# A change to a kernel

A Trainium2 kernel in raw Bass. Each change is traced through the code before it is run; then its result is given, and at the end why.

## The inputs

From the reference program:

~~~python
kernel_name = 'mk_gnn_resnorm_d4_gnn_r16_0a25a1'
~~~

The reference program's inputs, by name, type and shape:

~~~text
x: float32 [3125, 256]
src: int32 [53125]
dst: int32 [53125]
edge_type_3: int32 [53125]
edge_type_8: int32 [53125]
edge_weight: float32 [53125]
node_type_4: int32 [3125]
L0_gnn_W: float32 [256, 256]
L0_gnn_M: float32 [256, 256]
L1_gnn_W0: float32 [256, 256]
L1_gnn_al0: float32 [4, 64]
L1_gnn_ar0: float32 [4, 64]
L1_gnn_b0: float32 [256]
L1_gnn_W1: float32 [256, 256]
L1_gnn_al1: float32 [4, 64]
L1_gnn_ar1: float32 [4, 64]
L1_gnn_b1: float32 [256]
L2_gnn_W_Q: float32 [3, 4, 8, 32, 32]
L2_gnn_W_K: float32 [3, 4, 8, 32, 32]
L2_gnn_W_V: float32 [3, 4, 8, 32, 32]
L2_gnn_W_E: float32 [3, 3, 8, 32, 32]
L2_gnn_mu: float32 [3, 8, 3]
L2_gnn_Wo: float32 [3, 256, 256]
L2_gnn_bo: float32 [3, 256]
L2_gnn_ln1_g: float32 [3, 256]
L2_gnn_ln1_b: float32 [3, 256]
L2_gnn_ln2_g: float32 [3, 256]
L2_gnn_ln2_b: float32 [3, 256]
L2_gnn_w1: float32 [3, 256, 1024]
L2_gnn_b1: float32 [3, 1024]
L2_gnn_w2: float32 [3, 1024, 256]
L2_gnn_b2: float32 [3, 256]
L2_gnn_out_g: float32 [256]
L2_gnn_out_b: float32 [256]
L3_gnn_weight: float32 [8, 8192]
~~~

## The kernel

This version passes the check below. Parts that the changes do not touch are left out, as marked.

~~~python
from collections import namedtuple
from contextlib import ExitStack, contextmanager
import numpy as np
import concourse.bass as bass
from concourse import mybir
F32 = mybir.dt.float32
BF16 = mybir.dt.bfloat16
I32 = mybir.dt.int32
ALU = mybir.AluOpType
ACT = mybir.ActivationFunctionType
AX = mybir.AxisListType
P = 128
N = 3125
D = 256
# ... lines 15 to 49 left out
class Link:
    def __init__(self, eng, sem, idle=None):
        self.idle = idle
        self.eng, self.sem, self.base, self.n, self.i, self.per = eng, sem, 0, 0, None, 0
    def do(self, ins):
        ins.then_inc(self.sem, 1)
        self.n += 1
        return self.n
    def wait(self, at=None):
        v = self.base + (self.n if at is None else at)
        self.eng.wait_ge(self.sem, v if self.i is None else self.i * self.per + v)
# ... lines 61 to 74 left out
def build(nc, io):
    out = io["out"]
# ... lines 77 to 104 left out
    H = keep("H", [P, T, D])
# ... lines 106 to 108 left out
    def stage():
        with nc.cleanup_on_exit():
            with ExitStack() as st:
                class S:
# ... lines 113 to 116 left out
                    def sem(self, name):
                        return nc.alloc_semaphore(nc.make_name(name, True))
# ... lines 119 to 126 left out
    def bc(ap, axis, n):
# ... lines 128 to 130 left out
        return v.to_broadcast(shape)
    with stage() as s:
        s_c, s_z, s_i = s.sem("c"), s.sem("z"), s.sem("i")
# ... lines 134 to 153 left out
    with ExitStack() as sorting:
# ... lines 155 to 159 left out
        with stage() as s:
# ... lines 161 to 166 left out
            s_in, s_p, s_r, s_v, s_t, s_pad, s_fill, s_d, s_si = (s.sem(n) for n in ("in", "p", "r", "v", "t", "pad", "fill", "d", "si"))
            most, whole = (RG - 1) * RP * EP, (EJ - 1) * EP
            with nc.Block() as blk:
                @blk.scalar
                def _(e):
                    e.wait_ge(s_fill, 2)
                    for to, name in ((rows_i[:, 2, :], "edge_type_3"), (rows_i[:, 3, :], "edge_type_8"), (rows[:, F_W, :], "edge_weight")):
                        e.dma_start(to[:, 0:(RG - 1) * EP].rearrange("p (g e) -> p g e", g=RG - 1),
                                    io[name][0:most].rearrange("(g p e) -> p g e", g=RG - 1, p=RP)).then_inc(s_in, 16)
                        e.dma_start(to[0:RP - 1, (RG - 1) * EP:RG * EP],
                                    io[name][most:whole].rearrange("(p e) -> p e", p=RP - 1)).then_inc(s_in, 16)
                        e.dma_start(to[RP - 1:RP, (RG - 1) * EP:(RG - 1) * EP + LASTCOL],
                                    io[name][whole:E].unsqueeze(0)).then_inc(s_in, 16)
                    e.wait_ge(s_in, 240)
                    e.dma_start(X[:, 0:T - 1, :], io["x"][0:(T - 1) * P, :].rearrange("(t p) d -> p t d", p=P)
                                ).then_inc(s_d, 16)
                    e.dma_start(X[0:TAIL, T - 1, :], io["x"][(T - 1) * P:N, :]).then_inc(s_d, 16)
                    e.wait_ge(s_d, 32)
                @blk.sync
                def _(e):
                    def load(to, name):
                        e.dma_start(to[:, 0:(RG - 1) * EP].rearrange("p (g e) -> p g e", g=RG - 1),
                                    io[name][0:most].rearrange("(g p e) -> p g e", g=RG - 1, p=RP)).then_inc(s_in, 16)
                        e.dma_start(to[0:RP - 1, (RG - 1) * EP:RG * EP],
                                    io[name][most:whole].rearrange("(p e) -> p e", p=RP - 1)).then_inc(s_in, 16)
                        e.dma_start(to[RP - 1:RP, (RG - 1) * EP:(RG - 1) * EP + LASTCOL],
                                    io[name][whole:E].unsqueeze(0)).then_inc(s_in, 16)
# ... lines 194 to 245 left out
        with stage() as s:
            oh = s.sb("oh", [EP, 2, SORT_J, P], BF16)
            pc = [s.ps(f"pc{k}", [P, 512]) for k in range(2)]
            s_o, s_m, s_e = (s.sem(n) for n in ("o", "m", "e"))
            with nc.Block() as blk:
# ... lines 251 to 260 left out
                def _(e):
                    def step(u, par, i):
                        e.wait_ge(s_o, u + 1)
                        e.wait_ge(s_e, u + 1)
# ... lines 265 to 271 left out
                def _(e):
                    e.sem_inc(s_e, 2)
                    def step(u, par, i):
                        e.wait_ge(s_m, u + 3)
                        nc.scalar.copy(pref[:, :, bass.ds(u * SORT_J + 1, SORT_J)],
                                       pc[par][:, 0:SORT_J * T].rearrange("p (j t) -> p t j", t=T)).then_inc(s_e, 1)
                    steps(e, NSORT, step)
        with stage() as s:
# ... lines 280 to 301 left out
            s_vp, s_up, s_tp, s_mp, s_pr, s_qt, s_qm = (s.sem(n) for n in ("vp", "up", "tp", "mp", "pr", "qt", "qm"))
            s_qp, s_qn, s_ts, s_kt = (s.sem(n) for n in ("qp", "qn", "ts", "kt"))
# ... lines 304 to 324 left out
            py = s.ps("py", [P, 512])
# ... lines 326 to 328 left out
            s_tri, s_o, s_t, s_a, s_l, s_v, s_f, s_r, s_go, s_out = (
                s.sem(n) for n in ("tri", "o", "t", "a", "l", "v", "f", "r", "go", "out"))
            s_w, s_xt, s_xe, s_py, s_pw, s_ey, s_ew, s_ti, s_tz, s_tr, s_tt, s_ab = (
                s.sem(n) for n in ("w", "xt", "xe", "py", "pw", "ey", "ew", "ti", "tz", "tr", "tt", "ab"))
            s_d = [s.sem("d0"), s.sem("d1")]
            s_yo = [s.sem("yo0"), s.sem("yo1")]
            with nc.Block() as blk:
                @blk.sync
                def _(e):
                    def load(u):
# ... lines 339 to 341 left out
                        e.dma_start(drow[:, u % 2, :, :].rearrange("p j e -> p (j e)")[:, 0:n],
                                    io["dst"][u * SORT_J * EP:u * SORT_J * EP + n].unsqueeze(0)
                                    .to_broadcast([EP, n])).then_inc(s_d[u % 2], 16)
# ... lines 345 to 349 left out
                    e.dma_start(W[:, 0, :, :], io["L0_gnn_W"].rearrange("(h p) m -> p h m", p=P)).then_inc(s_w, 16)
                    e.dma_start(W[:, 1, :, :], io["L0_gnn_M"].rearrange("(h p) m -> p h m", p=P)).then_inc(s_w, 16)
                    e.wait_ge(s_tz, 1)
                    e.dma_start(ty_i[0:T - 1, :], io["node_type_4"][0:(T - 1) * P].rearrange("(t p) -> t p", p=P)).then_inc(s_ti, 16)
                    e.dma_start(ty_i[T - 1:T, 0:TAIL], io["node_type_4"][(T - 1) * P:N].unsqueeze(0)).then_inc(s_ti, 16)
# ... lines 355 to 429 left out
                def _(e):
                    def rows(t):
                        e.wait_ge(s_pw, t + 1)
                        nc.scalar.copy(H[:, t, :] if t < T else beyond_h[:, :], pw[:, 0:D]).then_inc(s_ew, 1)
# ... lines 434 to 471 left out
                def _(e):
# ... lines 473 to 491 left out
                    for u in range(NSORT):
# ... lines 493 to 541 left out
                        e.wait_ge(s_d[u % 2], u // 2 * 16 + 16)
# ... lines 543 to 601 left out
    def attend(Qs, heads, row, at_k, idx, table, scratch, lay, plus=None):
# ... lines 603 to 616 left out
        with stage() as s:
            if dots:
                ring = s.sb("ring", [P, NEAR, (RW + 1) * W8])
                far = H[:, :, :].rearrange("p t d -> p (t d)")[:, 0:(WC - NEAR) * (RW + 1) * W8].rearrange("p (c x) -> p c x", c=WC - NEAR)
# ... lines 621 to 625 left out
            else:
                ring = s.sb("ring", [P, RW, WC, row])
# ... lines 628 to 645 left out
            if plus is not None:
                bb = s.sb("bb", [P, D])
                s_bb = s.sem("bb")
# ... lines 649 to 654 left out
            (s_go, s_oh, s_ev, s_q, s_mul, s_red, s_T1, s_Gm, s_eg, s_T5, s_fac, s_fc, s_ex, s_m, s_pp,
             s_acc, s_d, s_ma, s_ab, s_ac, s_max) = (s.sem(n) for n in (
                 "go", "oh", "ev", "q", "mul", "red", "T1", "Gm", "eg", "T5", "fac", "fc", "ex", "m", "pp",
                 "acc", "d", "ma", "ab", "ac", "max"))
            s_mp, s_df, s_gr = s.sem("mp"), s.sem("df"), s.sem("gr")
            s_g = [[s.sem(f"g{b}{q}") for q in range(NQ)] for b in range(RW)]
            s_lo = [s.sem(f"lo{k}") for k in range(LOB)]
            with nc.Block() as blk:
                @blk.sync
                def _(e):
                    if plus is not None:
                        e.dma_start(bb[:, :], plus[1].unsqueeze(0).to_broadcast([P, D])).then_inc(s_bb, 16)
                    for k in range(2 * nw - (NQ - quads(nw - 1)) // 2):
                        if k >= LOB:
                            e.wait_ge(s_q, NP // 2 * (k - LOB + 1))
                        e.dma_start(oht[:, k % LOB, :], lo_row[:, k * NHALF:(k + 1) * NHALF].to_broadcast([P, NHALF])
                                    ).then_inc(s_lo[k % LOB], 16)
                @blk.gpsimd
                def _(e):
                    for w in range(nw):
                        for q in range(quads(w)):
                            if dots and w >= RW - 1:
                                e.wait_ge(s_pp, (w + 3 - RW) * NU + QU * (q + 1))
                            elif w >= RW:
# ... lines 679 to 683 left out
                            for c in range(4 * q, 4 * q + 4):
                                nc.gpsimd.indirect_dma_start(
                                    out=one(w, c, 0, row), out_offset=None, in_=table,
# ... lines 687 to 689 left out
                def _(e):
# ... lines 691 to 740 left out
                    def agg(w, n):
# ... lines 742 to 747 left out
                        elif n % QU == 0:
# ... lines 749 to 758 left out
                    for r in range(nw + 2):
                        for kind, p in order_t:
                            if kind == "l" and r + 1 < nw:
                                tn = tiles(r + 1)
                            elif kind == "Q" and 0 < r < nw and p < quads(r):
                                qrows(r, tl, p)
                            elif kind == "h" and 0 < r < nw:
                                qhalf(r, tl, p)
                            elif kind == "n" and r + 1 < nw:
                                qhalf(r + 1, tn, p)
                            elif kind == "G" and r >= 2:
# ... lines 770 to 772 left out
                            elif kind == "C" and 0 < r <= nw:
# ... lines 774 to 835 left out
                def _(e):
                    C, M = Link(e, s_d), Link(e, s_ma)
# ... lines 838 to 871 left out
                    def residual(t):
                        if t == 0:
                            e.wait_ge(s_bb, 16)
                        nc.vector.tensor_tensor(H[:, t, :], plus[0][:, t, :], bb[:, :], ALU.add)
# ... lines 876 to 934 left out
                    for r in range(nw + 2):
                        b = r - 2
                        for kind, p in order_v:
                            if kind == "s" and r < nw:
                                dot(r, p)
                            elif kind == "R" and r < nw:
                                red(r, p)
                            elif kind == "L" and r < nw:
                                leaky(r)
                            elif kind == "B" and r < T:
                                residual(r)
                            elif kind == "D" and 0 < r <= nw:
                                (D1, D2, D3)[p - 1](r - 1)
                            elif kind == "W" and b >= 0 and p < quads(b):
                                weigh(b, 4 * p, 4 * p + (2 if dots and p == NQ - 1 else 4)).then_inc(s_m, 1)
                            elif kind == "P" and b >= 1:
                                add(b - 1, tl, p)
                            elif kind == "t" and b >= 0:
                                tl = tiles(b)
                                rescale(b, tl)
                            elif kind == "A" and b >= 0 and p < count(b):
# ... lines 956 to 962 left out
    def sum_edges(idx, table, lo_s, tile_, w_s=None, sort=None):
        with stage() as s:
# ... lines 965 to 968 left out
            s_oh, s_p, s_v, s_ab, s_rl, s_go = (s.sem(n) for n in ("oh", "p", "v", "ab", "rl", "go"))
            if sort:
# ... lines 971 to 989 left out
                (s_in, s_ip, s_t, s_tp, s_w, s_gr, s_pv, s_y, s_yp, s_r, s_l, s_b, s_lo, s_lop, s_src, s_los, s_h, s_ld, s_lp, s_kt,
                 s_pn, s_x, s_xp) = (s.sem(n) for n in (
# ... lines 992 to 999 left out
            s_g = [[s.sem(f"g{b}{k}") for k in range(BP)] for b in range(RB)]
# ... lines 1001 to 1003 left out
            with nc.Block() as blk:
# ... lines 1005 to 1054 left out
                def _(e):
                    if sort:
# ... lines 1057 to 1081 left out
                        for nw, parts, at in ((NWS, part_s, 0), (NW, part_p, part_s)):
                            e.wait_ge(s_l, 2 if at else 1)
                            for k in range(parts):
                                n = min(LW, nw - LW * k)
                                nc.tensor.matmul(pp[(at + k) % 8][:, 0:n * 2 * LH], ones_r[:, :],
                                                 row_l[:, LW * k:LW * k + n, :, :].rearrange("o w h e -> o (w h e)"), start=True, stop=True
                                                 ).then_inc(s_b, 1)
# ... lines 1089 to 1101 left out
                def _(e):
                    if sort:
                        nc.scalar.copy(acc[:, :, 0:D], H[:, :, :]).then_inc(s_h, 1)
# ... lines 1105 to 1136 left out
                def _(e):
                    if sort:
# ... lines 1139 to 1186 left out
                        def spread(a, nw, parts, at):
                            for k in range(parts):
                                n = min(LW, nw - LW * k)
                                e.wait_ge(s_b, at + k + 1)
# ... lines 1191 to 1226 left out
    KT = 5
    assert T % KT == 0 and NSORT == T + 1
    mv = keep("mv", [P, T, 2])
    WZ = D + 2 * HD
    def z_stage(first, name, Qs):
        src = X if first else H
        ok = lambda t: 0 <= t < T
        with stage() as s:
# ... lines 1235 to 1240 left out
            s_o = [s.sem(f"o{k}") for k in range(3)]
# ... lines 1242 to 1250 left out
            (s_w, s_ww, s_v, s_va, s_sq, s_rs, s_x, s_t, s_xe, s_m, s_z, s_er, s_y, s_z0, s_ez) = (s.sem(n) for n in (
                "w", "ww", "v", "va", "sq", "rs", "x", "t", "xe", "m", "z", "er", "y", "z0", "ez"))
            with nc.Block() as blk:
                @blk.sync
                def _(e):
                    e.dma_start(W[:, :, 0:D], io["L1_gnn_W" + name].rearrange("(h p) m -> p h m", p=P)).then_inc(s_w, 16)
                    for j, a in enumerate(("al", "ar")):
                        e.dma_start(ab[:, j, :], io["L1_gnn_" + a + name].rearrange("h d -> (h d)").unsqueeze(0).to_broadcast([P, D])
# ... lines 1259 to 1265 left out
                def _(e):
                    for t in range(T):
                        e.wait_ge(s_va if first else s_y, t + 1)
# ... lines 1269 to 1291 left out
                def _(e):
                    for u in range(-1, T + 4):
                        if first and ok(u):
                            e.wait_ge(s_va, u + 1)
# ... lines 1296 to 1316 left out
                def _(e):
# ... lines 1318 to 1321 left out
                    for u in range(-1, T + 2):
                        if first:
                            if ok(u):
                                L.step(nc.vector.scalar_tensor_tensor(X[:, u, :], acc[:, u, 0:D], 0.0, X[:, u, :], ALU.max, ALU.add))
                                L.step(nc.vector.bn_stats(st[:, u % 2, :], X[:, u, :]))
                                nc.vector.bn_aggr(mv[:, u, :], st[:, u % 2, :]).then_inc(s_va, 1)
                            t = u - 1
                            if ok(t):
# ... lines 1330 to 1332 left out
                                e.wait_ge(s_va, t + 1)
                                nc.vector.tensor_scalar(X[:, t, :], X[:, t, :], mv[:, t, 0:1], rs[:, t:t + 1],
                                                        ALU.subtract, ALU.mult).then_inc(s_x, 1)
                        else:
                            t = u + 1
                            if ok(t):
                                for h in range(4):
                                    c = slice(h * D // 4, (h + 1) * D // 4)
                                    last = nc.vector.scalar_tensor_tensor(Y[:, t % 3, c], acc[:, t, c], r[:, t, h:h + 1], H[:, t, c],
                                                                          ALU.mult, ALU.add)
                                last.then_inc(s_y, 1)
                            if ok(u):
                                e.wait_ge(s_ez, u + 1)
                                L.step(nc.vector.tensor_scalar(Y[:, u % 3, :], Y[:, u % 3, :], 0.0, None, ALU.max))
                                nc.vector.scalar_tensor_tensor(H[:, u, :], Z[:, u % 3, :], -1.0, Y[:, u % 3, :], ALU.add, ALU.add
# ... lines 1348 to 1361 left out
    def gnn1(src_i, lay):
        for first, name, plus in ((True, "0", (X, io["L1_gnn_b0"])), (False, "1", (H, io["L1_gnn_b1"]))):
# ... lines 1364 to 1370 left out
    HALFS = range(2)
    NR = 8
    FB = 4 * D // P
    HBANKS = [range(0, 3), range(3, 6), range(6, 8)]
    def dense_stage(l, nxt, Qs=None, idx8_i=None, w_s=None, lay=None, lo_s=None, tile_=None):
        front, end = l is not None, nxt is None
        with stage() as s:
            steps_ = range(-1 if front else -2, T + 11)
            ok = lambda t: 0 <= t < T
            tail = [s.ps(f"tail{k}", [P, 512]) for k in range(4)]
            s_v, s_xm, s_f, s_xt, s_gm, s_kv, s_q, s_h, s_z, s_q0 = (s.sem(n) for n in (
                "v", "xm", "f", "xt", "gm", "kv", "q", "h", "z", "q0"))
            s_sq = s.sem("sq")
            if front:
                w1 = s.sb("w1", [P, 2, 4 * D])
                w2 = s.sb("w2", [P, FB, D])
                Wo = s.sb("Wo", [P, 2, D])
                b1 = s.sb("b1", [P, FB])
                rows = s.sb("rows", [P, 8, D])
                bo, b2, g1, c1, g2, c2, og, ob = (rows[:, k, :] for k in range(8))
                r = s.sb("r", [P, T, HD])
                xa = s.sb("xa", [P, 2, D])
                xc = s.sb("xc", [P, 2, D])
                hT = s.sb("hT", [P, 2, FB, P])
                R1 = s.sb("R1", [P, 4, D])
                st = s.sb("st", [P, 4, 6])
                mva = s.sb("mva", [P, 2, 4, 2])
                rs = s.sb("rs", [P, 2, 4])
                pac = s.ps("pac", [P, 512])
# ... lines 1400 to 1410 stand in the diff
                r = s.sb("r", [P, T, HD])
                Y = s.sb("Y", [P, 3, D])
                Z = s.sb("Z", [P, 3, D])
                st = s.sb("st", [P, 2, 6])
                s_kx, s_y, s_z0, s_ez, s_va, s_kt = (s.sem(n) for n in ("kx", "y", "z0", "ez", "va", "kt"))
            if not end:
                W = s.sb("W", [P, HD, KW])
                WK = s.sb("WK", [P, HD, HW])
                WKT = s.sb("WKT", [HW, HD, P])
                WE = s.sb("WE", [HW, NE, HD, HW])
                mus = s.sb("mus", [P, HD, NE])
                q1 = s.sb("q1", [P, D])
                room = (X[:, :, :].rearrange("p t d -> p (t d)") if front else s.sb("room", [P, 26 * D])[:, :])
                xm = room[:, 0:8 * D].rearrange("p (b h m x) -> p b h m x", b=2, h=HD, m=NT)
                xT = room[:, 8 * D:16 * D].rearrange("p (b h n) -> p b h n", b=2, h=HD)
                kv = room[:, 16 * D:26 * D].rearrange("p (b c h x) -> p b c h x", b=2, h=HD, x=HW)
                s_wp, s_wq, s_mu, s_t, s_e2, s_m2, s_wt = (s.sem(n) for n in ("wp", "wq", "mu", "t", "e2", "m2", "wt"))
                s_o = [s.sem("o0"), s.sem("o1")]
                pt, po = tail[0], tail[1:4]
            else:
                NHS = 5
                W3 = s.sb("W3", [P, 2, NR, P])
                hs = s.sb("hs", [P, NHS, NR, D])
                xx = s.sb("xx", [P, 2, D])
                s_kx, s_w3, s_x, s_x3, s_y, s_fx, s_xx, s_g3, s_cd, s_ca = (
                    s.sem(n) for n in ("kx", "w3", "x", "x3", "y", "fx", "xx", "g3", "cd", "ca"))
                s_kt = s.sem("kt")
                s_ho = [s.sem(f"ho{k}") for k in range(NHS)]
                pt, p3 = tail[0], tail[1:4]
            def kinds(u):
                k = [n for n, d in enumerate((1, 5, 6, 7) if end else (1, 5)) if ok(u - d)]
                return (k[0], k[-1] + 1) if k else (0, 0)
            if front:
                n_va, n_sq = {}, {}
                c = d = 0
                for u in steps_:
                    k0, k1 = kinds(u)
                    c, d = c + k1 - k0, d + (k1 > k0)
                    n_va[u], n_sq[u] = c, d
            with nc.Block() as blk:
                @blk.sync
                def _(e):
                    row = lambda name: io["L2_gnn_" + name][l:l + 1, :]
                    def back(k):
# ... lines 1455 to 1468 stand in the diff
                            e.dma_start(rows[:, k, :], row(name).to_broadcast([P, D])).then_inc(s_g2, 16)
                        for k in range(2, T // KT):
                            back(k)
                        for k, name in ((6, "out_g"), (7, "out_b")):
                            if end:
                                e.dma_start(rows[:, k, :], io["L2_gnn_" + name].unsqueeze(0).to_broadcast([P, D])).then_inc(s_g2, 16)
                    if not end:
                        for t in range(NT) if not front else ():
                            e.dma_start(WK[t * HW:(t + 1) * HW, :, :],
                                        io["L2_gnn_W_K"][nxt, t, :, :, :].rearrange("h d x -> d h x")).then_inc(s_wp, 16)
                        for t in range(NE) if not front else ():
                            e.dma_start(WE[:, t, :, :], io["L2_gnn_W_E"][nxt, t, :, :, :].rearrange("h d x -> d h x")
                                        ).then_inc(s_wp, 16)
                        e.dma_start(mus[:, :, :].rearrange("p h t -> p (h t)"),
                                    io["L2_gnn_mu"][nxt:nxt + 1, :, :].rearrange("o h t -> o (h t)").to_broadcast([P, HD * NE])
                                    ).then_inc(s_mu, 16)
                        for t in range(NT):
                            for name, a in (("W_Q", 0), ("W_V", HW)):
                                e.dma_start(W[t * HW:(t + 1) * HW, :, a:a + HW],
                                            io["L2_gnn_" + name][nxt, t, :, :, :].rearrange("h d x -> d h x")).then_inc(s_wq, 16)
                    else:
                        e.dma_start(X[:, 0:T, :].rearrange("p t d -> p (t d)"), keep_x).then_inc(s_kx, 16)
                        e.dma_start(idx8_i[:, :], keep_i8).then_inc(s_kx, 16)
                        e.dma_start(w_s[:, :], keep_w).then_inc(s_kx, 16)
                        e.dma_start(lo_s[:, :], keep_lo).then_inc(s_kt, 16)
                        e.dma_start(tile_[:, :], keep_ts).then_inc(s_kt, 16)
                        e.wait_ge(s_z, 1)
                        for c in range(4):
                            for h in HALFS:
                                a = io["L3_gnn_weight"].rearrange("r (b i o) -> b i r o", b=HD, i=HW)[4 * h + c]
# ... lines 1499 to 1504 left out
                    for t in range(T):
                        if not front and t % 5 == 0:
                            e.wait_ge(s_h, t + 5)
                            e.dma_start(keep_x[:, t * D:(t + 5) * D], H[:, t:t + 5, :].rearrange("p t d -> p (t d)")).then_inc(s_kx, 16)
                        if not end:
# ... lines 1510 to 1515 left out
                            if front and t % KT == KT - 1:
                                e.wait_ge(s_h, t + 1)
                                e.dma_start(keep_h[:, (t + 1 - KT) * D:(t + 1) * D],
                                            H[:, t + 1 - KT:t + 1, :].rearrange("p t d -> p (t d)")).then_inc(s_kh, 16)
                        else:
                            e.wait_ge(s_cd, 2 * t + 2)
                            e.wait_ge(s_ca, 2 * t + 2)
                            e.dma_start(tab_h.rearrange("(r t p) d -> p r t d", r=NR, p=P)[:, :, t, :], hs[:, t % NHS, :, :]
                                        ).then_inc(s_ho[t % NHS], 16)
                    if not end:
                        e.wait_ge(s_o[0], 32 * ((T + 1) // 2))
                        e.wait_ge(s_o[1], 32 * (T // 2))
                        if not front:
                            e.wait_ge(s_kx, 16 * (T // 5))
                            e.wait_ge(s_kt, 64)
                        else:
                            e.wait_ge(s_kh, 16 * (T // KT))
                    else:
                        e.wait_ge(s_kt, 32)
                        for k in range(NHS):
                            e.wait_ge(s_ho[k], 16 * (T // NHS))
                @blk.gpsimd
                def _(e):
                    if end:
                        nc.gpsimd.memset(W3[:, :, :, :], 0.0).then_inc(s_z, 1)
                    for u in steps_:
                        if front and ok(u + 1):
# ... lines 1543 to 1549 stand in the diff
                        if not end and ok(t):
                            e.wait_ge(s_xa if front else s_y, t + 1)
                            nc.gpsimd.memset(acc[:, t, :], 0.0)
                        t = u - 8
                        if end and ok(t):
                            e.wait_ge(s_x, t + 1)
                            nc.gpsimd.tensor_copy(acc[:, t, 0:D], X[:, t, :])
                        t = u - 1
# ... lines 1558 to 1564 stand in the diff
                        t = u - 5
                        if not end and ok(t):
                            e.wait_ge(s_h, t + 1)
                            if t >= 2:
                                e.wait_ge(s_f, 2 * t - 2)
                            nc.gpsimd.tensor_tensor(
                                xm[:, t % 2, :, :, :], bc(H[:, t, :].rearrange("p (h x) -> p h x", h=HD), 2, NT),
                                bc(bc(masks[:, t, :], 1, HD), 3, HW), ALU.mult).then_inc(s_xm, 1)
                @blk.tensor
                def _(e):
                    def A(t):
                        e.wait_ge(s_n, t + 1)
                        if ok(t - 3):
                            e.wait_ge(s_xc, t - 2)
                        elif t >= 1:
                            e.wait_ge(s_xa, t)
                        for h in HALFS:
                            last = nc.tensor.transpose(pac[:, h * P:(h + 1) * P], acc[:, t, h * P:(h + 1) * P], ident[:, :])
                        last.then_inc(s_ta, 1)
                    def B(t):
                        if t == 0:
                            e.wait_ge(s_wo, 16)
                        e.wait_ge(s_xa, t + 1)
                        if ok(t - 4):
                            e.wait_ge(s_pe, t - 3)
                        elif t >= 1:
                            e.wait_ge(s_pb, t)
                        for h in HALFS:
                            last = nc.tensor.matmul(pbe[:, 0:D], xa[:, t % 2, h * P:(h + 1) * P], Wo[:, h, :],
                                                    start=(h == 0), stop=(h == 1))
                        last.then_inc(s_b, 1)
                    def C(t):
                        e.wait_ge(s_l1, t + 1)
                        if ok(t + 2):
                            e.wait_ge(s_xa, t + 3)
                        else:
                            e.wait_ge(s_xc, t)
                        for h in HALFS:
# ... lines 1603 to 1610 stand in the diff
                        for f in range(4):
                            for h in HALFS:
                                fb = 4 * g + f
                                last = nc.tensor.matmul(ph[g][:, f * P:(f + 1) * P], w1[:, h, fb * P:(fb + 1) * P],
                                                        xc[:, t % 2, h * P:(h + 1) * P], start=(h == 0), stop=(h == 1))
                        last.then_inc(s_d, 1)
                    def E_(t):
                        if t == 0:
                            e.wait_ge(s_w2, 16)
                        e.wait_ge(s_ge, 2 * t + 2)
                        if ok(t + 3):
                            e.wait_ge(s_pb, t + 4)
                        else:
                            e.wait_ge(s_pe, t)
                        for f in range(FB):
                            last = nc.tensor.matmul(pbe[:, 0:D], hT[:, t % 2, f, :], w2[:, f, :],
                                                    start=(f == 0), stop=(f == FB - 1))
                        last.then_inc(s_e, 1)
                    def F_(t, k):
                        e.wait_ge(s_xm, t + 1)
                        if 2 * t + k >= 1:
                            e.wait_ge(s_xt, 2 * t + k)
                        for j in range(4):
                            last = nc.tensor.transpose(pt[:, j * P:(j + 1) * P],
                                                       xm[:, t % 2, 4 * k + j, :, :].rearrange("p m x -> p (m x)"), ident[:, :])
# ... lines 1636 to 1648 left out
                    def FX(t):
# ... lines 1650 to 1652 left out
                        for h in HALFS:
# ... lines 1654 to 1712 left out
                def _(e):
                    if front and not end:
                        for t in range(NT):
                            e.dma_start(WK[t * HW:(t + 1) * HW, :, :],
                                        io["L2_gnn_W_K"][nxt, t, :, :, :].rearrange("h d x -> d h x")).then_inc(s_wp, 16)
                        for t in range(NE):
                            e.dma_start(WE[:, t, :, :], io["L2_gnn_W_E"][nxt, t, :, :, :].rearrange("h d x -> d h x")
                                        ).then_inc(s_wp, 16)
                    def EA(t):
                        e.wait_ge(s_ta, t + 1)
                        if t >= 2:
                            e.wait_ge(s_b, t - 1)
                        nc.scalar.copy(xa[:, t % 2, :], pac[:, 0:D]).then_inc(s_xa, 1)
                    def SQ(u):
                        k0, k1 = kinds(u)
                        if k1 > k0:
                            e.wait_ge(s_va, n_va[u])
                            if u - 2 in n_sq and n_sq[u - 2]:
                                e.wait_ge(s_rc, n_sq[u - 2])
                            nc.scalar.activation(rs[:, u % 2, k0:k1], mva[:, u % 2, k0:k1, 1], ACT.Sqrt, bias=eps_c[:, :]
                                                 ).then_inc(s_sq, 1)
                    def GE(t, g):
                        e.wait_ge(s_d, 2 * t + g + 1)
                        if t >= 2:
                            e.wait_ge(s_e, t - 1)
                        for f in range(4):
                            last = nc.scalar.activation(hT[:, t % 2, 4 * g + f, :], ph[g][:, f * P:(f + 1) * P], ACT.Gelu,
                                                        bias=b1[:, 4 * g + f:4 * g + f + 1])
                        last.then_inc(s_ge, 1)
                    def EC(t):
                        e.wait_ge(s_tc, t + 1)
                        if t >= 2:
                            e.wait_ge(s_d, 2 * t - 2)
                        nc.scalar.copy(xc[:, t % 2, :], pac[:, 0:D]).then_inc(s_xc, 1)
# ... lines 1747 to 1766 left out
                    def H3(t, c):
                        e.wait_ge(s_g3, 4 * t + c + 1)
                        if t >= NHS:
                            e.wait_ge(s_ho[t % NHS], 16 * (t // NHS))
                        h, j = c // 2, c % 2
                        nc.scalar.copy(hs[:, t % NHS, 4 * j:4 * j + 4, h * P:(h + 1) * P],
                                       p3[(4 * t + c) % 3][:, :].rearrange("p (r x) -> p r x", r=4)).then_inc(s_ca, 1)
                    for u in steps_:
                        t = u + 1
                        if not front and ok(t):
                            e.wait_ge(s_y, t + 1)
                            nc.scalar.activation(Z[:, t % 3, :], Y[:, t % 3, :], ACT.Relu, scale=-1.0).then_inc(s_z0, 1)
                            e.wait_ge(s_z0, t + 1)
                            nc.scalar.activation(Z[:, t % 3, :], Z[:, t % 3, :], ACT.Exp, scale=-1.0).then_inc(s_ez, 1)
                        if not front and ok(u) and u % 5 == 4:
                            e.wait_ge(s_va, u + 1)
                            nc.scalar.activation(rs0[:, u - 4:u + 1], mv[:, u - 4:u + 1, 1], ACT.Sqrt, bias=eps_c[:, :]
                                                 ).then_inc(s_sq, 1)
                        if not end and u == 3:
                            for k in range(2):
                                e.wait_ge(s_t, k + 1)
                                nc.scalar.copy(WKT[:, 4 * k:4 * k + 4, :].rearrange("p j x -> p (j x)"), tail[k][0:HW, :]
                                               ).then_inc(s_e2, 1)
                        if front:
                            if ok(u):
# ... lines 1792 to 1798 stand in the diff
                            EF(u - 6, 0)
                        if end and ok(u - 9):
                            H3(u - 9, 1)
                        if front:
                            if ok(u - 3):
                                GE(u - 3, 1)
                            if ok(u - 2):
                                EC(u - 2)
                        if not end and ok(u - 6):
                            EF(u - 6, 1)
                        if end and ok(u - 8):
                            EX(u - 8)
                        if not end and ok(u - 7):
                            KV(u - 7)
                        if end and ok(u - 9):
                            H3(u - 9, 3)
                @blk.vector
                def _(e):
                    L = Link(e, s_v)
                    def N(t):
                        nc.vector.tensor_tensor(acc[:, t, 0:D].rearrange("p (h x) -> p h x", h=HD),
                                                acc[:, t, 0:D].rearrange("p (h x) -> p h x", h=HD),
                                                bc(r[:, t, :], 2, HW), ALU.mult).then_inc(s_n, 1)
                    def QR(t):
                        e.wait_ge(s_q0, t + 1)
# ... lines 1824 to 1841 left out
                    for u in steps_:
# ... lines 1843 to 1853 left out
                        if front:
                            tb, te, t3, t4, par = u - 1, u - 5, u - 6, u - 7, u % 2
                            k0, k1 = kinds(u)
                            if ok(te):
                                e.wait_ge(s_e, te + 1)
                                e.wait_ge(s_r1, te + 1)
                                nc.vector.tensor_tensor(H[:, te, :], pbe[:, 0:D], R1[:, te % 4, :], ALU.add).then_inc(s_pe, 1)
                            if ok(tb):
                                e.wait_ge(s_b, tb + 1)
                                e.wait_ge(s_hb, tb + 1)
                                nc.vector.tensor_tensor(H[:, tb, :], pbe[:, 0:D], H[:, tb, :], ALU.add).then_inc(s_pb, 1)
                            if end and ok(t3):
                                L.do(nc.vector.bn_stats(st[:, 2, :], H[:, t3, :]))
# ... lines 1867 to 1870 left out
                            if ok(te):
                                e.wait_ge(s_pe, te + 1)
                                L.do(nc.vector.bn_stats(st[:, 1, :], H[:, te, :]))
                            if ok(tb):
                                e.wait_ge(s_pb, tb + 1)
                                L.do(nc.vector.bn_stats(st[:, 0, :], H[:, tb, :]))
                            if k1 > k0:
                                L.wait()
                                for k in reversed(range(k0, k1)):
                                    nc.vector.bn_aggr(mva[:, par, k, :], st[:, k, :]).then_inc(s_va, 1)
                        if not front:
                            t = u + 1
                            if ok(t):
                                for h in range(4):
                                    c = slice(h * D // 4, (h + 1) * D // 4)
                                    last = nc.vector.scalar_tensor_tensor(Y[:, t % 3, c], acc[:, t, c], r[:, t, h:h + 1], H[:, t, c],
                                                                          ALU.mult, ALU.add)
                                last.then_inc(s_y, 1)
                            if ok(u):
                                e.wait_ge(s_ez, u + 1)
                                L.step(nc.vector.scalar_tensor_tensor(Y[:, u % 3, :], Y[:, u % 3, :], 0.0, Z[:, u % 3, :],
                                                                      ALU.max, ALU.add))
                                L.step(nc.vector.scalar_tensor_tensor(X[:, u, :], Y[:, u % 3, :], -1.0, X[:, u, :],
                                                                      ALU.add, ALU.add))
                                L.step(nc.vector.bn_stats(st[:, u % 2, :], X[:, u, :]))
                                nc.vector.bn_aggr(mv[:, u, :], st[:, u % 2, :]).then_inc(s_va, 1)
                            if u >= 5 and u % 5 == 0 and u <= T:
                                e.wait_ge(s_sq, u // 5)
                                e.wait_ge(s_va, u)
                                L.step(nc.vector.reciprocal(rs0[:, u - 5:u], rs0[:, u - 5:u]))
                                for t in range(u - 5, u):
                                    nc.vector.tensor_scalar(H[:, t, :], X[:, t, :], mv[:, t, 0:1], rs0[:, t:t + 1],
                                                            ALU.subtract, ALU.mult).then_inc(s_h, 1)
                        if not end and ok(u - 8):
                            QR(u - 8)
                        if end and ok(u - 9):
# ... lines 1907 to 1913 stand in the diff
                            nc.vector.reciprocal(rs[:, par, k0:k1], rs[:, par, k0:k1]).then_inc(s_rc, 1)
                            e.wait_ge(s_rc, n_sq[u])
                            e.wait_ge(s_va, n_va[u])
                            def first_half(t, k, g):
                                L.do(nc.vector.scalar_tensor_tensor(H[:, t, :], H[:, t, :], mva[:, par, k, 0:1], g,
                                                                    ALU.subtract, ALU.mult))
                            def second_half(t, k, c):
                                return nc.vector.scalar_tensor_tensor(H[:, t, :], H[:, t, :], rs[:, par, k:k + 1], c,
                                                                      ALU.mult, ALU.add)
                            if ok(tb):
                                first_half(tb, 0, g1)
                            if ok(te):
                                first_half(te, 1, g2)
                            if end and ok(t3):
                                first_half(t3, 2, og)
                            if end and ok(t4):
                                nc.vector.tensor_scalar(X[:, t4, :], X[:, t4, :], mva[:, par, 3, 0:1], rs[:, par, 3:4],
                                                        ALU.subtract, ALU.mult).then_inc(s_x, 1)
                            L.wait()
                            if ok(tb):
                                second_half(tb, 0, c1).then_inc(s_l1, 1)
                            if ok(te):
                                second_half(te, 1, c2).then_inc(s_h, 1)
                            if end and ok(t3):
                                second_half(t3, 2, ob).then_inc(s_y, 1)
# ... lines 1939 to 1941 left out
                                nc.vector.tensor_tensor(X[:, t3, :], X[:, t3, :], H[:, t3, :], ALU.add).then_inc(s_x3, 1)
# ... lines 1943 to 1956 left out
    def gnn3():
# ... lines 1958 to 1964 left out
        with stage() as s:
# ... lines 1966 to 1968 left out
            s_v, s_va, s_sq, s_rs, s_x, s_y, s_o = (s.sem(n) for n in ("v", "va", "sq", "rs", "x", "y", "o"))
            NG = T // KT
            OWN = 2
            with nc.Block() as blk:
                @blk.sync
                def _(e):
                    for g in range(NG):
                        if g < NG - 1:
                            e.wait_ge(s_x, KT * g + KT)
                            e.dma_start(out[g * KT * P:(g + 1) * KT * P, :].rearrange("(t p) d -> p t d", p=P),
                                        X[:, g * KT:(g + 1) * KT, :]).then_inc(s_o, 16)
                        else:
                            e.wait_ge(s_x, T - OWN)
                            e.dma_start(out[g * KT * P:(T - OWN) * P, :].rearrange("(t p) d -> p t d", p=P),
                                        X[:, g * KT:T - OWN, :]).then_inc(s_o, 16)
# ... lines 1984 to 1989 left out
                def _(e):
                    def root(g):
                        e.wait_ge(s_va, KT * g + KT)
                        nc.scalar.activation(rs[:, g * KT:(g + 1) * KT], mv[:, g * KT:(g + 1) * KT, 1], ACT.Sqrt, bias=eps_c[:, :]
                                             ).then_inc(s_sq, 1)
                    def apply(g):
                        e.wait_ge(s_rs, 2 * g + 2)
                        for t in range(g * KT, min((g + 1) * KT, T - OWN)):
# ... lines 1998 to 2005 left out
                def _(e):
                    L = Link(e, s_v)
                    def measure(g):
                        for t in range(g * KT, (g + 1) * KT):
                            L.do(nc.vector.bn_stats(st[:, t, :], acc[:, t, 0:D]))
                        L.wait()
                        for t in range(g * KT, (g + 1) * KT):
                            nc.vector.bn_aggr(mv[:, t, :], st[:, t, :]).then_inc(s_va, 1)
                    def scales(g):
                        c = slice(g * KT, (g + 1) * KT)
                        e.wait_ge(s_sq, g + 1)
                        e.wait_ge(s_va, KT * g + KT)
# ... lines 2018 to 2037 left out
_INS = ["x", "src", "dst", "edge_type_3", "edge_type_8", "edge_weight", "node_type_4", "L0_gnn_W", "L0_gnn_M",
        "L1_gnn_W0", "L1_gnn_al0", "L1_gnn_ar0", "L1_gnn_b0", "L1_gnn_W1", "L1_gnn_al1", "L1_gnn_ar1", "L1_gnn_b1",
        "L2_gnn_W_Q", "L2_gnn_W_K", "L2_gnn_W_V", "L2_gnn_W_E", "L2_gnn_mu", "L2_gnn_Wo", "L2_gnn_bo",
        "L2_gnn_ln1_g", "L2_gnn_ln1_b", "L2_gnn_ln2_g", "L2_gnn_ln2_b", "L2_gnn_w1", "L2_gnn_b1", "L2_gnn_w2",
        "L2_gnn_b2", "L2_gnn_out_g", "L2_gnn_out_b", "L3_gnn_weight"]
def kernel(**inputs):
# ... lines 2044 to 2046 left out
    arrays, io = {}, {}
    for name in _INS:
        a = np.ascontiguousarray(inputs[name])
        arrays[f"in_{name}"] = a
        io[name] = nc.dram_tensor(f"in_{name}", a.shape, mybir.dt.from_np(a.dtype), kind="ExternalInput").ap()
    io["out"] = nc.dram_tensor("out_0", (N, D), F32, kind="ExternalOutput").ap()
    build(nc, io)
    r = _run(nc, [arrays], core_ids=[0])
    return r.results[0]["out_0"]
~~~

## The check

Each version is built for the chip and then run in the instruction-level simulator with its race detector on. The run must end, and the outputs must be finite and agree with the reference within bounds. A version can fail by a data race, a semaphore race, a deadlock, NaN or inf, wrong values, a read of memory that it has not written, or a refusal by the build. The simulator fills memory that was never written with NaN and refuses most reads of bytes that still belong to an earlier tile.

## Change 1, to the kernel above

~~~diff
--- before.py
+++ after.py
@@ -1400,11 +1400,12 @@
                 pbe = s.ps("pbe", [P, 512])
                 ph = [s.ps(f"ph{k}", [P, 512]) for k in range(2)]
                 NG = 4 if end else 2
-                s_bo, s_g2, s_kh = s.sem("bo"), s.sem("g2"), s.sem("kh")
+                s_bo, s_b2, s_g2, s_kh = s.sem("bo"), s.sem("b2"), s.sem("g2"), s.sem("kh")
+                s_w1 = [s.sem("w1a"), s.sem("w1b")]
                 s_hl = [s.sem(f"hl{k}") for k in range(T // KT)]
                 was = keep_x if l == 0 else keep_h
-                (s_wo, s_gb, s_w1, s_w2, s_n, s_ta, s_xa, s_b, s_hb, s_pb, s_va, s_rc, s_l1, s_r1, s_tc, s_xc, s_d, s_ge, s_e,
-                 s_pe) = (s.sem(n) for n in ("wo", "gb", "w1", "w2", "n", "ta", "xa", "b", "hb", "pb", "va", "rc", "l1", "r1",
+                (s_wo, s_gb, s_w2, s_n, s_ta, s_xa, s_b, s_hb, s_pb, s_va, s_rc, s_l1, s_r1, s_tc, s_xc, s_d, s_ge, s_e,
+                 s_pe) = (s.sem(n) for n in ("wo", "gb", "w2", "n", "ta", "xa", "b", "hb", "pb", "va", "rc", "l1", "r1",
                                              "tc", "xc", "d", "ge", "e", "pe"))
             else:
                 rs0 = s.sb("rs0", [P, T])
@@ -1455,14 +1456,20 @@
                         e.dma_start(H[:, k * KT:(k + 1) * KT, :].rearrange("p t d -> p (t d)"), was[:, k * KT * D:(k + 1) * KT * D]
                                     ).then_inc(s_hl[k], 16)
                     if front:
+                        e.dma_start(Wo[:, :, :], io["L2_gnn_Wo"][l, :, :].rearrange("(h p) m -> p h m", p=P)).then_inc(s_wo, 16)
                         e.dma_start(bo, row("bo").to_broadcast([P, D])).then_inc(s_bo, 16)
-                        back(0)
-                        e.dma_start(Wo[:, :, :], io["L2_gnn_Wo"][l, :, :].rearrange("(h p) m -> p h m", p=P)).then_inc(s_wo, 16)
-                        for k, name in ((2, "ln1_g"), (3, "ln1_b"), (1, "b2")):
+                        e.dma_start(H[:, 0, :], was[:, 0:D]).then_inc(s_hl[0], 16)
+                        for k, name in ((2, "ln1_g"), (3, "ln1_b")):
                             e.dma_start(rows[:, k, :], row(name).to_broadcast([P, D])).then_inc(s_gb, 16)
-                        e.dma_start(w1[:, :, :], io["L2_gnn_w1"][l, :, :].rearrange("(h p) m -> p h m", p=P)).then_inc(s_w1, 16)
                         with nc.allow_non_contiguous_dma(reason="1024 words"):
-                            e.dma_start(b1[:, :], row("b1").rearrange("o (f p) -> p (o f)", p=P)).then_inc(s_w1, 16)
+                            e.dma_start(b1[:, :], row("b1").rearrange("o (f p) -> p (o f)", p=P)).then_inc(s_w1[0], 16)
+                        for g in HALFS:
+                            e.dma_start(w1[:, :, g * 2 * D:(g + 1) * 2 * D],
+                                        io["L2_gnn_w1"][l, :, g * 2 * D:(g + 1) * 2 * D].rearrange("(h p) m -> p h m", p=P)
+                                        ).then_inc(s_w1[g], 16)
+                            if g == 0:
+                                e.dma_start(H[:, 1:KT, :].rearrange("p t d -> p (t d)"), was[:, D:KT * D]).then_inc(s_hl[0], 16)
+                        e.dma_start(b2, row("b2").to_broadcast([P, D])).then_inc(s_b2, 16)
                         back(1)
                         e.dma_start(w2[:, :, :], io["L2_gnn_w2"][l, :, :].rearrange("(f p) m -> p f m", p=P)).then_inc(s_w2, 16)
                         for k, name in ((4, "ln2_g"), (5, "ln2_b")):
@@ -1543,7 +1550,9 @@
                             t = u + 1
                             if t == 0:
                                 e.wait_ge(s_bo, 16)
-                            if t % KT == 0:
+                            if t == 1:
+                                e.wait_ge(s_hl[0], 32)
+                            elif t % KT == 0:
                                 e.wait_ge(s_hl[t // KT], 16)
                             nc.gpsimd.tensor_tensor(H[:, t, :], H[:, t, :], bo, ALU.add).then_inc(s_hb, 1)
                         t = u - 2
@@ -1558,7 +1567,7 @@
                         if front and ok(t):
                             e.wait_ge(s_l1, t + 1)
                             if t == 0:
-                                e.wait_ge(s_gb, 48)
+                                e.wait_ge(s_b2, 16)
                             if t >= 4:
                                 e.wait_ge(s_pe, t - 3)
                             nc.gpsimd.tensor_tensor(R1[:, t % 4, :], H[:, t, :], b2, ALU.add).then_inc(s_r1, 1)
@@ -1603,8 +1612,8 @@
                             last = nc.tensor.transpose(pac[:, h * P:(h + 1) * P], H[:, t, h * P:(h + 1) * P], ident[:, :])
                         last.then_inc(s_tc, 1)
                     def D_(t, g):
-                        if t == 0 and g == 0:
-                            e.wait_ge(s_w1, 32)
+                        if t == 0:
+                            e.wait_ge(s_w1[g], 16 if g else 32)
                         e.wait_ge(s_xc, t + 1)
                         if t >= 1:
                             e.wait_ge(s_ge, 2 * t - 1 + g)
@@ -1792,7 +1801,7 @@
                                 EA(u)
                             if ok(u - 3):
                                 if u == 3:
-                                    e.wait_ge(s_w1, 32)
+                                    e.wait_ge(s_w1[0], 32)
                                 GE(u - 3, 0)
                             SQ(u)
                         if not end and ok(u - 6):
@@ -1907,7 +1916,7 @@
                             H3(u - 9, 0)
                         if front and k1 > k0:
                             if u == 1:
-                                e.wait_ge(s_gb, 48)
+                                e.wait_ge(s_gb, 32)
                             if u == 5:
                                 e.wait_ge(s_g2, 16 * NG)
                             e.wait_ge(s_sq, n_sq[u])
~~~

### Trace

1. The hunks in order.
   - Semaphores: adds `s_b2`; `s_w1` becomes a list of two; the tuple and its name list each lose the "w1" entry.
   - Sync queue: `Wo` moves first. `back(0)` splits into `H[:, 0, :]` and `H[:, 1:KT, :]`, both incrementing `s_hl[0]`. `b2` gets its own semaphore. `w1` splits into column halves 0:512 and 512:1024, and `b1` counts on `s_w1[0]`.
   - GpSimd, block for `t = u + 1`: waits on `s_hl[0]` at t = 0 and t = 1.
   - GpSimd, `R1` block: `s_gb` 48 becomes `s_b2` 16.
   - TensorE `D_`: waits on `s_w1[g]`.
   - ScalarE at u = 3: waits on `s_w1[0]` for 32.
   - VectorE at u = 1: `s_gb` 48 becomes 32.

2. Names. The tuple has `s_wo, s_gb, s_w2, ...` and the strings "wo", "gb", "w2", ... in step with it, so the unpacking stays aligned. `s_b2` uses "b2", a string absent from the tuple. The list names "w1a" and "w1b" are new. Net growth is two semaphores, with no SBUF or PSUM growth. This closes.

3. `s_gb`. The producers are now rows 2 and 3, each adding 16, for a total of 32. The vector wait at u = 1 is `e.wait_ge(s_gb, 32)`, the whole total. Its readers are `g1` (row 2) and `c1` (row 3). At u = 1, tb = 0, the first trip with k1 > k0, since `kinds` needs ok(u - 1). `ln2` rows 4 and 5 stay under `s_g2`. Row 1 is read by GpSimd as `b2`, behind `s_b2` at 16, its single DMA's total. This closes.

4. `s_w1[0]`. The producers are `b1` (16) and `w1[:, :, 0:512]` (16), total 32. Both consumers, `D_(0, 0)` and the ScalarE wait at u = 3, wait for 32, so no subset of the two DMAs meets them. `s_w1[1]` has one DMA and `D_(0, 1)` waits for 16.
   The columns read are `fb*P:(fb+1)*P` with fb = 4g + f. With g = 0 they span 0 to 511 and with g = 1 they span 512 to 1023, each inside its own half. Does ScalarE read `b1` in GE(0, 1) unguarded? GE(0, 0) in the same trip stands behind the 32 wait and b1 is one DMA, so all eight columns have landed. This closes.

5. Shapes. `w1[:, :, g*512:(g+1)*512]` is [128, 2, 512]. The source `[l, :, g*512:...]` is [256, 512], rearranged to [128, 2, 512]. These match. `H[:, 0, :]` is [128, 256] against `was[:, 0:D]`. `H[:, 1:KT, :]` flattens to 1024 columns against `was[:, D:KT*D]`, also 1024. Together they cover what `back(0)` covered. Only `back(1)` and `back(2...)` follow, so block 0 is not loaded twice. This closes.

6. `s_wo`, `s_bo`. Each still has one DMA in front of a wait for 16 (`B(0)` and GpSimd t = 0). Moving `Wo` forward adds no dependency. This closes.

7. `s_hl[0]`. The increments are:
   - `e.dma_start(H[:, 0, :], was[:, 0:D]).then_inc(s_hl[0], 16)`
   - `e.dma_start(H[:, 1:KT, :]..., was[:, D:KT * D]).then_inc(s_hl[0], 16)`

   The waits on GpSimd, by trip, are:
   - u = -1, t = 0: `t == 1` is false and `0 % 5 == 0`, so `wait_ge(s_hl[0], 16)`.
   - u = 0, t = 1: `wait_ge(s_hl[0], 32)`.
   - t = 2, 3, 4: none, covered by the 32.
   - t = 5: `wait_ge(s_hl[1], 16)`, one DMA. The middle t = 10 and last t = 20 behave the same on `s_hl[2]` and `s_hl[4]`.

   The wait for 32 is the full total and is sound. The wait for 16 is half of it.

8. Question: can the wait for 16 be met by anything other than the first DMA? Between the two issues the sync queue carries rows 2 and 3, `b1` and the first `w1` half. These are all `dma_start` lines, with no `wait_ge` among them. The second DMA is therefore issued whether or not GpSimd has passed its wait and whether or not the first DMA has landed.
   Both may be in flight on one semaphore. "DMA: Bandwidth & Descriptors" in the Trainium skill says the 16 of a DMA that runs on 16 engines is sixteen separate +1 writes from engines that finish independently, that completion is not FIFO per issuing engine, and that two in-flight DMAs sharing a semaphore can satisfy an intermediate wait early.
   With 128 partitions both transfers spread over 16 engines. For example, engines 0 to 7 finished with both transfers and 8 to 15 with neither give 16, while half of `H[:, 0, :]` is missing.

9. Does anything else order the second DMA behind the wait? It reads `was` and writes H blocks 1 to 4. No printed line makes sync wait on `s_hb` or on any GpSimd progress before it. The four intervening DMAs only make the early fill unlikely in time; they impose no order. The semaphore can receive the second DMA's increments before or after the wait for 16.

10. Consequence. GpSimd's `tensor_tensor(H[:, 0, :], H[:, 0, :], bo, ALU.add)` depends on that wait alone for the loaded data. In modelled time the first DMA would probably land first and the values would be right. What fails is the uniqueness of the wait: increments from different, unordered DMAs can meet it.

11. Deadlock check. The total on `s_hl[0]` is 32 and the largest wait is 32. `s_b2` reaches 16, `s_gb` 32, and `s_w1` 32 and 16. The sync queue has no new waits. No hang arises.

12. Weighing. The operand shapes, row guards and weight-half guards close. The remaining fault is the wait for 16 on `s_hl[0]`, to which two unordered DMAs add 16 each. It is structural, present on every schedule of the `front` stage, and met at its first GpSimd trip. A data race on `H[:, 0, :]` is the physical result of the same fault, but the detector should name the semaphore first. The forecast is a semaphore race.

Verdict before the run: it fails with a semaphore race (chance of passing: 8 in 100).

### Result

The version failed with a semaphore race.

~~~text
SemaphoreRace: SP (I-62665) increments semaphore 117:hl0_62616 from 16 to 32 and is not ordered after Pool (I-62776)'s wait for it >= 16, which can be met by SP (I-62660) (incremented it to 16) and also by this update: on hardware the wait may pass after either.
~~~

## Trying a fix

Steps 7 to 9 found this. SP I-62660 is likely the load of `H[:, 0, :]`, SP I-62665 the load of `H[:, 1:KT, :]`, and Pool I-62776 the wait for 16 on `hl0` at t = 0. The first load needs a semaphore of its own.

~~~diff
--- before.py
+++ after.py
@@ -1403,4 +1403,5 @@
                 s_bo, s_b2, s_g2, s_kh = s.sem("bo"), s.sem("b2"), s.sem("g2"), s.sem("kh")
                 s_w1 = [s.sem("w1a"), s.sem("w1b")]
+                s_hf = s.sem("hf")
                 s_hl = [s.sem(f"hl{k}") for k in range(T // KT)]
                 was = keep_x if l == 0 else keep_h
@@ -1459,5 +1460,5 @@
                         e.dma_start(Wo[:, :, :], io["L2_gnn_Wo"][l, :, :].rearrange("(h p) m -> p h m", p=P)).then_inc(s_wo, 16)
                         e.dma_start(bo, row("bo").to_broadcast([P, D])).then_inc(s_bo, 16)
-                        e.dma_start(H[:, 0, :], was[:, 0:D]).then_inc(s_hl[0], 16)
+                        e.dma_start(H[:, 0, :], was[:, 0:D]).then_inc(s_hf, 16)
                         for k, name in ((2, "ln1_g"), (3, "ln1_b")):
                             e.dma_start(rows[:, k, :], row(name).to_broadcast([P, D])).then_inc(s_gb, 16)
@@ -1551,6 +1552,8 @@
                             if t == 0:
                                 e.wait_ge(s_bo, 16)
-                            if t == 1:
-                                e.wait_ge(s_hl[0], 32)
+                            if t == 0:
+                                e.wait_ge(s_hf, 16)
+                            elif t == 1:
+                                e.wait_ge(s_hl[0], 16)
                             elif t % KT == 0:
                                 e.wait_ge(s_hl[t // KT], 16)
~~~

At t = 0 GpSimd waits for 16 on `s_hf`, which only the load of row block 0 raises. At t = 1 it waits for 16 on `s_hl[0]`, which only the load of blocks 1 to 4 raises. Each wait is its semaphore's whole total, so no other update can meet it and none hangs. The cost is one more semaphore per front stage. A left-out user of `s_hl[0]`, or a second fault hidden so far, is the remaining risk and looks small. Chance of passing: 91 in 100.

The patched version passed the check.

The pass confirms that the separate semaphore removes the race, and that no second fault was hidden behind it in the check; the patched version was not run on a chip. The patch cures the fault: `s_hf` and `s_hl[0]` each have one load and a wait for its full 16. It keeps the split and gives up one semaphore. Waiting for 32 at t = 0 would also close the race, but would give up the early start on block 0.

## Why change 1 failed

The rule behind the message, for DMA increments and a `>=` wait: an increment that the wait does not count must be ordered after that wait or after the increments it counted. The load of `H[:, 1:KT, :]` is ordered after neither. Before the change, `back(0)` was the one DMA on this semaphore and the wait took its full count. On a chip, the add of `bo` could read part of `H[:, 0, :]` before it has landed (not run).

The trace in hindsight. The forecast was right. Steps 7 to 9 decided it, and they hold, as does the example of eight engines finished with both transfers, which does give 16. Step 10's "would probably land first" and step 12's "the detector should name the semaphore first" were guesses; the result bears out both: in the message SP I-62660 brings the semaphore to 16 before SP I-62665 takes it to 32. The pass of the patched version agrees with the closings on `s_gb`, `s_b2` and `s_w1`, which it leaves unchanged.

To carry over. When one DMA load is split in two on the same semaphore, check every wait for less than the new total: unless the second DMA is ordered after that wait or after the increments it counts, raise the wait to the new total, or give the part needed early its own semaphore.
